# A change to a kernel

A Trainium2 kernel in raw Bass. Each change is traced through the code before it is run; then its result is given, and at the end why.

## The inputs

The reference program's inputs, by name, type and shape:

~~~text
L0_attn_x: float32 [2, 2048, 256]
L0_attn_w_attn: float32 [256, 768]
L0_attn_b_attn: float32 [768]
L0_attn_w_proj: float32 [256, 256]
L0_attn_b_proj: float32 [256]
L0_ffn_w_gate: float32 [704, 256]
L0_ffn_w_up: float32 [704, 256]
L0_ffn_w_down: float32 [256, 704]
L0_c: float32 [2, 256]
L0_wmod: float32 [256, 1536]
~~~

## The kernel

This version passes the check below. Parts that the changes do not touch are left out, as marked.

~~~python
import struct
from contextlib import ExitStack
import concourse.bass as bass
from concourse import mybir
F32 = mybir.dt.float32
BF16 = mybir.dt.bfloat16
U32 = mybir.dt.uint32
ALU = mybir.AluOpType
ACT = mybir.ActivationFunctionType
AX = mybir.AxisListType
P = 128
B, T, C = 2, 2048, 256
H = 16
HD = C // H
I = 704
QB = 16
NT = T // P
GT = 512
NG = T // GT
CT = C // P
QUAD = 4
NQUAD = B * H // QUAD
QC = QUAD * HD
EPS = 1e-5
NEG = -3.0e38
IW = [P] * (I // P) + [I % P]
WR = 88
WA = I // WR
TERMS = [(0, 0), (0, 1), (0, 2), (1, 0), (1, 1), (2, 0)]
KR = HD * len(TERMS)
# ... lines 31 to 34 left out
STRIP = 32
# ... lines 36 to 38 left out
BELOW = 1.0 - 2.0 ** -16
GROW = 1.0 + 2.0 ** -21
SHRINK = 1.0 - 2.0 ** -21
UP = 2.0 ** 22
FLOOR = 1.5 * UP
def need(eng, sem, value):
    if isinstance(value, int) and value < 1:
        return
    eng.wait_ge(sem, value)
# ... lines 48 to 52 left out
class Chain:
    def __init__(self, eng, sem, base=0):
        self.eng, self.sem, self.base, self.n = eng, sem, base, 0
    def __call__(self, ins, passed=None):
        ins.then_inc(self.sem, 1)
        self.n += 1
        if passed is not None:
            wait_apart(self.eng, self.sem, self.base + self.n, passed)
        else:
            self.eng.wait_ge(self.sem, self.base + self.n)
def block_kernel(nc, x, w_attn, b_attn, w_proj, b_proj, w_gate, w_up, w_down, c, wmod, out):
    qs_dram = nc.dram_tensor("q_parts", [3, B * C, T], BF16, kind="Internal").ap()
    ks_dram = nc.dram_tensor("k_parts", [3, B * C, T], BF16, kind="Internal").ap()
    v_dram = nc.dram_tensor("v_rows", [B, T, C], F32, kind="Internal").ap()
    y_dram = nc.dram_tensor("y_rows", [B, T, C], F32, kind="Internal").ap()
    neg_dram = nc.dram_tensor("neg_rows_dram", [NG, 3, QUAD, GT // P, P], BF16, kind="Internal").ap()
    with ExitStack() as keep:
        def sb(name, shape, dt=F32):
            return keep.enter_context(nc.sbuf_tensor(name, shape, dt))
        kept = dict(
# ... lines 73 to 79 stand in the diff
            v_out=[keep.enter_context(nc.semaphore(f"v_out{u}")) for u in range(2)],
            qk_in=[keep.enter_context(nc.semaphore(f"qk_in{j}")) for j in range(2)],
            banks=keep.enter_context(nc.psum_tensor("banks", [P, 8, 512], F32)),
        )
        with ExitStack() as ring:
# ... lines 85 to 91 stand in the diff
    wg = spare[0:WR, 0:size].rearrange("p (a c) -> p a c", c=C)
    wu = spare[0:WR, size:2 * size].rearrange("p (a c) -> p a c", c=C)
    wd = spare[:, 2 * size:2 * size + CT * I].rearrange("p (m i) -> p m i", i=I)
    return wg, wu, wd
def weight_pieces(kept):
    wg, wu, wd = raw_weights(kept)
# ... lines 98 to 116 stand in the diff
    TG = GT // P
    M = 2 * CT
    N = B * NG
    SCALE = HD ** -0.5
    ORDER = [("first", 0), ("first", 1), ("rest", 0), ("first", 2), ("rest", 1), ("first", 3), ("rest", 2), ("rest", 3)]
    with ExitStack() as ctx:
        def sb(name, shape, dt=F32):
            return ctx.enter_context(nc.sbuf_tensor(name, shape, dt))
        def sem(name):
            return ctx.enter_context(nc.semaphore(name))
        cc, ec = sb("cc", [P, CT, B]), sb("ec", [P, CT, B])
# ... lines 128 to 138 left out
        spare2 = kept["spare2"]
        parts = spare2[:, 0:6 * 1024].bitcast(BF16).rearrange("p (u m t n) -> p u m t n", u=2, m=M, t=3)
        vs = spare2[:, 6 * 1024:8 * 1024].rearrange("p (u t c) -> p u t c", u=2, t=TG)
        c_in, wm_in, wa_in, bias_in, misc_in = (sem(n) for n in ("c_in", "wm_in", "wa_in", "bias_in", "misc_in"))
        x_in = [sem(f"x_in{u}") for u in range(2)]
        zeroed, idents, consts = sem("zeroed"), sem("idents"), sem("consts")
        c_exp, c_silu, cols_mm, cols_ok = sem("c_exp"), sem("c_silu"), sem("cols_mm"), sem("cols_ok")
        bias_mm, bias_ok, wab_ok = sem("bias_mm"), sem("bias_ok"), sem("wab_ok")
        dve_own, pool_own = sem("dve_own"), sem("pool_own")
# ... lines 148 to 151 left out
        parts_out, v_out = kept["parts_out"], kept["v_out"]
# ... lines 153 to 155 left out
        def load_x(eng, n):
            b, i, u = where(n)
            eng.dma_start(xg[:, u, :, :], x[b, i * GT:(i + 1) * GT, :].rearrange("(t p) c -> p t c", p=P))\
               .then_inc(x_in[u], 16)
        @block.sync
        def _(sp):
            sp.dma_start(wm[:], wmod[:, 0:2 * C].rearrange("(t p) n -> p t n", p=P)).then_inc(wm_in, 16)
            load_x(sp, 0)
            sp.dma_start(wa[:], w_attn.rearrange("(t p) n -> p t n", p=P)).then_inc(wa_in, 16)
            sp.dma_start(bv_row[:], b_attn[2 * C:3 * C].rearrange("(a n) -> a n", a=1)).then_inc(bias_in, 16)
            sp.dma_start(bqk_in[:], b_attn[0:2 * C].rearrange("(m p) -> p m", p=P),
# ... lines 167 to 173 stand in the diff
                    sp.wait_ge(third_ok, M * n + m + 1)
                    dram = qs_dram if m < CT else ks_dram
                    row = b * C + (m % CT) * P
                    sp.dma_start(dram[:, row:row + P, i * GT:(i + 1) * GT].rearrange("t p n -> p t n"),
                                 parts[:, u, m, :, :]).then_inc(parts_out[u], 16)
                sp.wait_ge(v_ok, 2 * n + 2)
                sp.dma_start(v_dram[b, i * GT:(i + 1) * GT, :].rearrange("(t p) c -> p t c", p=P), vs[:, u, :, :])\
                  .then_inc(v_out[u], 16)
                if n == NG:
                    for w in range(2):
                        sp.wait_ge(parts_out[w], 16 * M * (NG // 2))
# ... lines 185 to 382 left out
def load_pieces(sp, kept, qs_dram, ks_dram, G, place, j, pieces):
    lo, hi = [(0, GT), (GT, T)][j]
    rows, heads = slice(G * QC, (G + 1) * QC), slice(place * QUAD, (place + 1) * QUAD)
    for r, side, t in pieces:
        dst, dram = ((kept["q_in"], qs_dram), (kept["k_in"], ks_dram))[side]
        sp.dma_start(dst[r * HD:(r + 1) * HD, heads, lo:hi],
                     dram[t, rows, lo:hi].rearrange("(h d) n -> d h n", d=HD)).then_inc(kept["qk_in"][j], 16)
STEPS = [(qb, kt) for qb in range(NG) for kt in range((qb + 1) * GT // P)]
UNITS = []
# ... lines 392 to 395 left out
            _n = GT // _keys
            UNITS += [(_qb, _t, (_h, _n), _j, _keys, _j == _qb) for _h in range(0, QUAD, _n)]
NS, NU, NP = len(STEPS), len(UNITS), 2 * len(STEPS)
# ... lines 399 to 410 stand in the diff
LOADS = {2 + i: (0, PIECES[4 * i:4 * i + 4]) for i in range(3)} | {6 + i: (1, PIECES[i:i + 1]) for i in range(12)}
TURN_AFTER, Y_AFTER = 6, 3
# ... lines 413 to 425 left out
def script(kind):
    if kind == "ramp":
# ... lines 428 to 430 left out
        for qb in range(2):
            last = order.index(("unit", (1, max(u for u in AHEAD if UNITS[u][0] == qb))))
            order.insert(last + TURN_AFTER, ("max", (1, qb)))
        return [[order] + [[]] * (SLOTS - 1)]
    at = []
# ... lines 436 to 439 left out
    wanted = []
    for place, (ahead, u) in at:
        events[place].append(("unit", (ahead, u)))
        if closes(u):
            wanted.append((place + TURN_AFTER, ("max", (ahead, UNITS[u][0]))))
# ... lines 445 to 450 stand in the diff
OWN_MAX = 4
def count(kind, whats):
    return sum(event[0] in whats for slots in script(kind) for events in slots for event in events)
# ... lines 454 to 460 stand in the diff
    return (G - 1) * of("middle") + (of("ramp") + of("first"))
def events_before(G):
# ... lines 463 to 469 stand in the diff
            return ctx.enter_context(nc.sbuf_tensor(name, shape, dt))
        def sem(name):
            return ctx.enter_context(nc.semaphore(name))
# ... lines 473 to 478 left out
        part_max = sb("part_max", [P, 2, QUAD, GT // P, NG])
        neg, rem = sb("neg", [P, 16]), sb("rem", [P, 16])
        neg3 = sb("neg3", [P, 3, 16], BF16)
# ... lines 482 to 506 stand in the diff
        masked = sem("masked")
        dve_own = sem("dve_own2")
        block = ctx.enter_context(nc.Block())
# ... lines 510 to 528 left out
        def sync_part(sp, G, place, kind):
            events = list(ring(G, kind))
            if kind == "ramp":
                sp.dma_start(wm, wmod[:, 2 * C:6 * C].rearrange("(t p) n -> p t n", p=P)).then_inc(wm_in, 16)
            if G + 1 == NG:
                for u in range(2):
                    sp.wait_ge(kept["parts_out"][u], 16 * 2 * CT * NG)
                    sp.wait_ge(kept["v_out"][u], 16 * NG)
            if kind in ("first", "middle"):
                load_v(sp, G + 1)
            for s in range(NS):
                if s in LOADS and kind in ("first", "middle"):
                    j, pieces = LOADS[s]
                    if pieces[0] == PIECES[0]:
                        wait_apart(sp, qk_in[j], 16 * len(PIECES) * (G + 1), passed)
                    wait_apart(sp, sT_mm, NP * G + 2 * s, passed)
                    load_pieces(sp, kept, qs_dram, ks_dram, G + 1, (place + 1) % BUFS, j, pieces)
                if s == RAW_AT and 1 <= G <= 3:
                    sp.wait_ge(mod_mm, 2 * B)
                    sp.wait_ge(sT_mm, NP * G + 2 * s)
                    w = (w_gate.rearrange("(a p) c -> p a c", p=WR), w_up.rearrange("(a p) c -> p a c", p=WR),
                         w_down.rearrange("(m p) i -> p m i", p=P))[G - 1]
                    sp.dma_start(raw_weights(kept)[G - 1], w).then_inc(raw_in, 16)
                for _, _, (what, which), n, _ in [e for e in events if e[0] == s]:
                    event_no = events_before(G) + n + 1
                    if what == "max":
                        ahead, qb = which
                        sp.wait_ge(ring_read, event_no)
                        sp.dma_start(neg_dram[qb].rearrange("k h t q -> (k h t) q"), neg_rows[:]).then_inc(neg_out, 16)
                        sp.wait_ge(neg_out, 16 * (NG * (G + ahead) + qb + 1))
                        sp.dma_start(q_in[KR:KRM, bass.ds((place + ahead) % BUFS * QUAD, QUAD), qb * GT:(qb + 1) * GT],
                                     neg_dram[qb].rearrange("k h t q -> k h (t q)")).then_inc(rows_in[qb], 16)
                    elif what == "y" and which < 0:
# ... lines 562 to 567 stand in the diff
            v = v_in[buf if s >= 0 else (buf - 1) % BUFS]
            mid = (lo + GT) // 2 if GT - lo > 2 * P else GT
            lo, hi = (lo, mid) if half == 0 else (mid, GT)
            if half == 0:
                if kt == 0:
                    if qb == 0:
                        pe.wait_ge(v_ok, G + 1)
                        pe.wait_ge(mod_ok, 2 * B)
# ... lines 576 to 593 left out
        def tensor_part(pe, G, buf, kind):
# ... lines 595 to 621 left out
            def scores(s, p):
# ... lines 623 to 627 left out
                for h in (2 * p, 2 * p + 1):
                    for c in STRIPS:
                        mm = pe.matmul(sT[c:c + STRIP, h, lo:GT], k_in[:, buf * QUAD + h, kt * P + c:kt * P + c + STRIP],
# ... lines 631 to 634 left out
            for s in range(1 if kind == "ramp" else NS):
                for k in range(SLOTS):
                    for _, _, (what, which), n, bank in [e for e in events if e[:2] == (s, k)]:
# ... lines 638 to 640 left out
                        if what == "unit":
                            max_unit(*which, bank)
                        elif what == "max":
                            ahead, qb = which
# ... lines 645 to 650 stand in the diff
                        if k < 2:
                            scores(s, k)
                        elif s or kind != "first":
                            values(pe, G, buf, s - 1, k - 2)
        def finish_y(dve, chain, G, qb, event_no, bank):
            dve.wait_ge(ring_read, event_no)
            dve.wait_ge(y_turned, NG * G + qb + 1)
            o = banks[:, bank, :].rearrange("p (t h d) -> p t h d", t=4, h=QUAD)
            chain(dve.reciprocal(rsum[:], o[:, :, :, HD]))
            need(dve, y_out[qb % 2], 16 * (2 * G + qb // 2))
# ... lines 661 to 667 stand in the diff
                    if what == "unit":
                        ahead, u = which
                        qb, t, (h0, nh), j, keys, _ = UNITS[u]
                        dve.wait_ge(sQ_mm, NU * (G + ahead) + u + 1)
                        dve.reduce_max(part_max[:, qb % 2, h0:h0 + nh, t, j:j + 1],
                                       banks[:, bank, 0:nh * keys].rearrange("p (h k) -> p h k", h=nh),
                                       AX.X).then_inc(ring_read, 1)
                        if closes(u):
                            dve.wait_ge(ring_read, events_before(G) + n + 1)
# ... lines 677 to 682 left out
                            dve.tensor_tensor(neg3[:, 2, :], rem[:], neg3[:, 1, :], ALU.subtract).then_inc(neg_ok, 1)
                    elif what == "max":
                        ahead, qb = which
# ... lines 686 to 741 stand in the diff
                chain(dve.tensor_scalar(flip[:], mod[:, :, k, :], 0.0, 2.0, ALU.is_ge, ALU.mult))
                chain(dve.scalar_tensor_tensor(out=mod[:, :, k, :], in0=mod[:, :, k, :], scalar=-1.0,
                                               in1=mod[:, :, k, :], op0=ALU.mult, op1=ALU.max))
# ... lines 745 to 751 stand in the diff
            need(act, y_turned, NG * G + qb)
            act.activation(o_sb[:], o_ps, ACT.Copy).then_inc(o_ok, 1)
        def scalar_part(act, G, kind):
            for s, (qb, kt) in enumerate(STEPS):
                lo = max(0, kt * P - qb * GT)
                for p in range(2):
# ... lines 758 to 765 stand in the diff
                    take_o(act, G, qb - 1)
        def quads(eng, body):
# ... lines 768 to 771 left out
        LAST = NQUAD - 1
# ... lines 773 to 775 left out
        def _(sp):
            load_v(sp, 0)
# ... lines 778 to 789 stand in the diff
                pool.memset(v_in[i][:, :, :, HD:2 * HD], 1.0).then_inc(consts, 1)
            pool.wait_ge(consts, BUFS)
# ... lines 792 to 795 left out
            def part(G, buf, kind):
                for s, (qb, kt) in enumerate(STEPS):
                    if kt >= 4 * qb:
                        lo = kt * P - qb * GT
                        diagonal = probs[:, s % 2, :, lo:lo + P]
                        wait_apart(pool, exp_ok, NP * G + 2 * s + 2, passed)
                        pool.affine_select(out=diagonal, in_=diagonal, compare_op=ALU.is_ge, fill=0.0, base=0,
# ... lines 803 to 827 stand in the diff
            for i in range(2 * B):
                act.wait_ge(mod_mm, i + 1)
                act.activation(mod[:, i // 2, 2 * (i % 2):2 * (i % 2) + 2, :].rearrange("p a c -> p (a c)"), o_ps,
                               ACT.Copy).then_inc(mod_ok, 1)
# ... lines 832 to 834 left out
        def _(dve):
# ... lines 836 to 840 left out
        def _(pe):
# ... lines 842 to 849 left out
def ffn_phase(nc, kept, x, y_dram, out):
    banks, identf, mod = kept["banks"], kept["identf"], kept["mod"]
    NTILE = B * NT
# ... lines 853 to 855 left out
    HI = I // 2
    NK = len(IW)
    with ExitStack() as ctx:
        def sb(name, shape, dt=F32):
            return ctx.enter_context(nc.sbuf_tensor(name, shape, dt))
# ... lines 861 to 874 stand in the diff
        xn1, big1, xk1 = (sb(f"{k}_q1", [P, 2, C]) for k in ("xn", "big", "xk"))
        xn2, big2, xk2 = (sb(f"{k}_q2", [P, 2, I]) for k in ("xn", "big", "xk"))
        hqT = sb("hqT", [P, 2, CT, P])
# ... lines 878 to 888 stand in the diff
        q2 = {k: sem(f"{k}_2") for k in ("scaled", "normed", "magic", "rounded", "quantised")}
# ... lines 890 to 893 left out
        dve_own, pool_own = sem("dve_own3"), sem("pool_own3")
# ... lines 895 to 903 left out
        def tile(s, par, lag):
            n = s - lag
            if isinstance(s, int) and not 0 <= n < NTILE:
                return None
            return n, (par - lag) % 2
        def turn(n, b):
            return (n - b) // 2 + 1
        def x2_of(n):
            return x2[:, bass.ds(n, 1), :].rearrange("p a c -> p (a c)")
        def blocks(ap):
            return ap.rearrange("p (a b) -> p a b", b=QB)
        def spread(ap, nb):
            return ap.unsqueeze(2).to_broadcast([P, nb, QB])
# ... lines 917 to 926 stand in the diff
                    sp.dma_start(xt[:, b, :], x[b, bass.ds(jx * P, P), :]).then_inc(x_in[b], 16)
                if (t := tile(s, par, 7)):
# ... lines 929 to 937 left out
            for s in range(NTILE, NTILE + STAGES):
                step(s, s % 2, s // 2)
            for b in range(2):
# ... lines 941 to 957 stand in the diff
                    pool.wait_ge(q2["scaled"], n + 1)
# ... lines 959 to 964 stand in the diff
                    wait_apart(pool, moments, n + 1, passed)
                    pool.tensor_scalar(rstd[:, b:b + 1], mv[:, b, 1:2], EPS, None, ALU.add).then_inc(pool_own, 1)
# ... lines 967 to 969 left out
                if (t := tile(s, par, 5)):
                    n, b = t
                    pool.wait_ge(q2["rounded"], n + 1)
                    pool.tensor_tensor(blocks(act_in[:, b, 0:I]), blocks(xk2[:, b, :]), spread(sc2[:, b, :], NB2),
                                       ALU.mult).then_inc(q2["quantised"], 1)
            run(pool, step)
        @block.vector
        def _(dve):
# ... lines 978 to 982 left out
            def step(s, par):
                chain = Chain(dve, dve_own, before(s))
                early, norm, old, late = tile(s, par, 2), tile(s, par, 3), tile(s, par, 5), tile(s, par, 4)
# ... lines 986 to 992 stand in the diff
                    dve.wait_ge(down_mm, n + 1)
                    need(dve, out_done[b], 16 * (turn(n, b) - 1))
                    dve.tensor_tensor(ot[:, b, :], banks[:, 7, 0:C], x2_of(n), ALU.add).then_inc(out_ok, 1)
# ... lines 996 to 1031 left out
                if late:
# ... lines 1033 to 1036 left out
                    dve.tensor_tensor(act_in[:, b, 0:I].rearrange("p (a n) -> p a n", a=2),
                                      gate[:, b, :].rearrange("p (a n) -> p a n", a=2),
                                      banks[:, 4:6, 0:HI], ALU.mult).then_inc(h_ok, 1)
                    dve.wait_ge(h_ok, n + 1)
                    need(dve, q2["quantised"], n - 1)
                    chain(dve.tensor_reduce(am2[:, b, :], blocks(act_in[:, b, 0:I]), AX.X, ALU.max,
                                            apply_absolute_value=True))
# ... lines 1044 to 1053 stand in the diff
            def step(s, par):
                if (t := tile(s, par, 1)):
# ... lines 1056 to 1060 left out
                if (t := tile(s, par, 5)):
                    n, b = t
                    act.wait_ge(q2["normed"], n + 1)
# ... lines 1064 to 1076 left out
                if (t := tile(s, par, 6)):
# ... lines 1078 to 1083 left out
                    act.activation(h2T[:, 4:NK, :], banks[:, 2:4, HI:HI + P], ACT.Copy).then_inc(h2Tb_ok, 1)
                if (t := tile(s, par, 3)):
                    n, b = t
                    act.wait_ge(hqT_mm, n + 1)
# ... lines 1088 to 1099 stand in the diff
            def step(s, par):
                if (t := tile(s, par, 4)):
                    n, b = t
                    pe.wait_ge(hqT_ok, n + 1)
                    for wT, bank, free, done in ((wgT, 2, silu_ok, gate_mm), (wuT, 4, h_ok, up_mm)):
                        need(pe, free, n)
                        for a in range(2):
                            for k in range(CT):
                                mm = pe.matmul(banks[:, bank + a, 0:HI], hqT[:, b, k, :],
                                               wT[:, k, a * HI:(a + 1) * HI], start=(k == 0), stop=(k == CT - 1))
                        mm.then_inc(done, 1)
                if (t := tile(s, par, 6)):
# ... lines 1112 to 1114 left out
                    for k in range(4):
                        tr = pe.transpose(banks[:, 6, k * P:(k + 1) * P], act_in[:, b, k * P:(k + 1) * P], identf[:])
                    tr.then_inc(h2Ta_mm, 1)
                    need(pe, silu_ok, min(s - 3, NTILE) if isinstance(s, int) else s - 3)
                    need(pe, h2Tb_ok, n)
                    for k in range(4, NK):
                        tr = pe.transpose(banks[:, k - 2, HI:HI + P], act_in[:, b, k * P:(k + 1) * P], identf[:])
                    tr.then_inc(h2Tb_mm, 1)
                if (t := tile(s, par, 1)):
# ... lines 1124 to 1135 stand in the diff
                    need(pe, hqT_ok, n)
                    need(pe, yT_ok, min(s, NTILE) if isinstance(s, int) else s)
                    for k in range(CT):
                        tr = pe.transpose(banks[:, 0, C + k * P:C + (k + 1) * P], hn[:, b, k * P:(k + 1) * P], identf[:])
                    tr.then_inc(hqT_mm, 1)
# ... lines 1141 to 1148 stand in the diff
                        if k == 4:
                            pe.wait_ge(h2Tb_ok, n + 1)
                        mm = pe.matmul(banks[:, 7, 0:C], h2T[0:w, k, :], wdT_g[0:w, b, k, :],
                                       start=(k == 0), stop=(k == NK - 1))
                    mm.then_inc(down_mm, 1)
                if (t := tile(s, par, 0)):
                    n, b = t
                    pe.wait_ge(y_in[b], 16 * turn(n, b))
                    need(pe, yT_ok, n)
                    need(pe, hqT_ok, min(s - 2, NTILE) if isinstance(s, int) else s - 2)
# ... lines 1159 to 1171 stand in the diff
_OUTS = [((B, T, C), 'float32')]
def kernel(**inputs):
# ... lines 1174 to 1179 left out
    for name in _INS:
        a = _np.ascontiguousarray(inputs[name])
        arrays[f"in_{name}"] = a
        args.append(nc.dram_tensor(f"in_{name}", a.shape, _mybir.dt.from_np(a.dtype), kind="ExternalInput").ap())
    for i, (shape, dtype) in enumerate(_OUTS):
        dt = _mybir.dt.from_np(_np.dtype(dtype))
        args.append(nc.dram_tensor(f"out_{i}", shape, dt, kind="ExternalOutput").ap())
# ... lines 1187 to 1189 left out
~~~

## The check

Each version is built for the chip and then run in the instruction-level simulator with its race detector on. The run must end, and the outputs must be finite and agree with the reference within bounds. A version can fail by a data race, a semaphore race, a deadlock, NaN or inf, wrong values, a read of memory that it has not written, or a refusal by the build. The simulator fills memory that was never written with NaN and refuses most reads of bytes that still belong to an earlier tile. The race detector takes semaphore waits and drains, with what follows from them, as order. Queue order serves between TensorE's matmuls and transposes, except in the row-tile case below; on another engine it does not order a compute instruction's write after an earlier compute instruction's read, whatever the distance. It also counts as data races, when nothing orders them, two engines on one PSUM bank and 32-partition quadrant, reads included; two matmuls from different row tiles of one tiling mode into one bank and quadrant; and two Pool instructions in which different Q7 cores both read or both write the same 16 partitions, the cores being counted from each operand's start partition. A wait on an engine's compute instruction covers its earlier compute instructions. Most reads of SBUF or PSUM bytes last written under another tensor's name are refused, padding included.

## Change 1, to the kernel above

~~~diff
--- before.py
+++ after.py
@@ -73,7 +73,12 @@
             identf=sb("identf", [P, P]), identb=sb("identb", [P, P], BF16),
             mask_q=sb("mask_q", [P, P], BF16),
             sc=sb("sc", [P, CT, B]), mod=sb("mod", [P, B, 4, C]),
-            wproj=sb("wproj", [P, CT, C]), brow=sb("brow", [1, C]), gab3=sb("gab3", [3, B, C], BF16),
+            wproj=sb("wproj", [P, CT, C]), wproj_g=sb("wproj_g", [P, B, CT, C]),
+            bias=sb("bias", [P, C]), gab=sb("gab", [P, B, C]),
+            xt=sb("xt", [P, 2, C]), yt=sb("yt", [P, 2, C]),
+            y_in=[keep.enter_context(nc.semaphore(f"y_in{i}")) for i in range(2)],
+            x_in=[keep.enter_context(nc.semaphore(f"x_in3{i}")) for i in range(2)],
+            y_out=[keep.enter_context(nc.semaphore(f"y_out{i}")) for i in range(2)],
             nhalf=sb("nhalf", [P, 4]),
             spare=sb("spare", [P, SPARE]), spare2=sb("spare2", [P, 8 * 1024]),
             parts_out=[keep.enter_context(nc.semaphore(f"parts_out{u}")) for u in range(2)],
@@ -85,7 +90,7 @@
             kept["q_in"] = ring.enter_context(nc.sbuf_tensor("q_in", [KRM, BUFS * QUAD, T], BF16))
             kept["k_in"] = ring.enter_context(nc.sbuf_tensor("k_in", [KRM, BUFS * QUAD, T], BF16))
             front_phase(nc, kept, x, w_attn, b_attn, w_proj, b_proj, c, wmod, qs_dram, ks_dram, v_dram)
-            attention_phase(nc, kept, wmod, w_gate, w_up, w_down, qs_dram, ks_dram, v_dram, y_dram, neg_dram)
+            attention_phase(nc, kept, x, wmod, w_gate, w_up, w_down, qs_dram, ks_dram, v_dram, y_dram, neg_dram)
         ffn_phase(nc, kept, x, y_dram, out)
 def raw_weights(kept):
     spare, size = kept["spare"], WA * C
@@ -98,19 +103,31 @@
     half = WA // 2
     pieces = [(WR, w[:, half * a:half * (a + 1), :].rearrange("p a c -> p (a c)")) for w in (wg, wu) for a in range(2)]
     return pieces + [(P, wd[:, m, :]) for m in range(CT)]
-def weight_moves(kept, wgT, wuT, wdT):
+def turned_weights(kept):
+    spare2, size, full = kept["spare2"], CT * I, len(IW)
+    wdT_g = spare2[:, 0:B * full * C].rearrange("p (b k c) -> p b k c", b=B, k=full)
+    at = B * full * C + 18 * 64
+    wgT = spare2[:, at:at + size].rearrange("p (k i) -> p k i", k=CT)
+    wuT = spare2[:, at + size:at + 2 * size].rearrange("p (k i) -> p k i", k=CT)
+    return wgT, wuT, wdT_g
+def weight_moves(kept):
     wg, wu, wd = raw_weights(kept)
+    wgT, wuT, wdT_g = turned_weights(kept)
     half, full, moves = WA // 2, len(IW) - 1, []
     for w, wT in ((wg, wgT), (wu, wuT)):
         for a in range(2):
             for k in range(CT):
                 src = [(w[:, half * a + j, k * P:(k + 1) * P], j * WR, WR) for j in range(half)]
-                moves.append((P, src, half * WR, wT[:, k, half * WR * a:half * WR * (a + 1)]))
+                moves.append((P, src, half * WR, [(wT[:, k, half * WR * a:half * WR * (a + 1)], None)]))
     for m in range(CT):
         src = [(wd[:, m, k * P:(k + 1) * P], k * P, P) for k in range(4)]
-        moves.append((P, src, 512, wdT[:, 0:4, m * P:(m + 1) * P]))
-        moves.append((P, [(wd[:, m, 4 * P:5 * P], 0, P)], P, wdT[:, 4, m * P:(m + 1) * P]))
-        moves.append((IW[full], [(wd[:, m, full * P:I], 0, P)], P, wdT[0:IW[full], full, m * P:(m + 1) * P]))
+        cols = slice(m * P, (m + 1) * P)
+        gate = [kept["mod"][:, b, 3, cols] for b in range(B)]
+        moves.append((P, src, 512, [(wdT_g[:, b, 0:4, cols], gate[b].unsqueeze(1).to_broadcast([P, 4, P]))
+                                    for b in range(B)]))
+        moves.append((P, [(wd[:, m, 4 * P:5 * P], 0, P)], P, [(wdT_g[:, b, 4, cols], gate[b]) for b in range(B)]))
+        moves.append((IW[full], [(wd[:, m, full * P:I], 0, P)], P,
+                      [(wdT_g[0:IW[full], b, full, cols], gate[b][0:IW[full]]) for b in range(B)]))
     return moves
 def front_phase(nc, kept, x, w_attn, b_attn, w_proj, b_proj, c, wmod, qs_dram, ks_dram, v_dram):
     banks, identf, identb, sc = kept["banks"], kept["identf"], kept["identb"], kept["sc"]
@@ -167,7 +184,7 @@
                          allow_slow_non_contiguous=True).then_inc(bias_in, 16)
             load_x(sp, 1)
             sp.dma_start(kept["wproj"][:], w_proj.rearrange("(t p) n -> p t n", p=P)).then_inc(misc_in, 16)
-            sp.dma_start(kept["brow"][:], b_proj.rearrange("(a n) -> a n", a=1)).then_inc(misc_in, 16)
+            sp.dma_start(kept["bias"][:], b_proj.rearrange("(a n) -> a n", a=1).to_broadcast([P, C])).then_inc(misc_in, 16)
             for n in range(N):
                 b, i, u = where(n)
                 for m in range(M):
@@ -399,12 +416,11 @@
 SLOTS = 4
 MOD_AT = [30, 38, 46, 54]
 RAW_AT = 24
-SCALE_AT = {3: 0, 9: 1, 11: 2, 14: 3, 20: 4, 22: 5}
-NORM_AT = {4: 0, 12: 1, 13: 2, 16: 3, 24: 4, 25: 5}
-BIG_AT = {5: 0, 13: 1, 15: 2, 17: 3, 25: 4, 27: 5}
-ROUND_AT = {6: 0, 14: 1, 16: 2, 18: 3, 26: 4, 28: 5}
-BACK_AT = {7: 0, 15: 1, 17: 2, 19: 3, 27: 4, 29: 5}
-GATES_AT, ROW_AT = 30, 32
+SCALE_QUADS, PIECE_QUADS = (3, 4), (4, 5)
+SCALE_AT = {10: 0, 18: 1, 34: 2}
+PIECE_AT = {12: [0], 24: [1, 2]}
+GATES_AT = 24
+MOVE_FROM, MOVES = 26, 2 * 2 * CT + 3 * CT
 AHEAD = [u for u in range(NU) if UNITS[u][0] < 2 or (UNITS[u][0] == 2 and UNITS[u][1] < 3)]
 BEHIND = [u for u in range(NU) if u not in AHEAD]
 HALF = 20
@@ -445,6 +461,8 @@
     for qb in range(-1 if kind != "first" else 0, NG - 1):
         last = -1 if qb < 0 else max(s for s in range(NS) if STEPS[s][0] == qb)
         wanted.append(((last + Y_AFTER) * SLOTS, ("y", qb)))
+    if kind == "last":
+        wanted += [(MOVE_FROM * SLOTS + 3 * i, ("move", i)) for i in range(MOVES)]
     for place, event in sorted(wanted):
         events[min(place, NS * SLOTS - 1)].append(event)
     return [events[s * SLOTS:(s + 1) * SLOTS] for s in range(NS)]
@@ -454,7 +472,7 @@
 def own_links(kind):
     return count(kind, ("y",)) + OWN_MAX * sum(event[0] == "unit" and closes(event[1][1]) for slots in script(kind)
                                                for events in slots for event in events)
-ANY = ("unit", "max", "y")
+ANY = ("unit", "max", "y", "move")
 def before(G, of):
     if isinstance(G, int) and G < 1:
         return 0 if G < 0 else of("ramp")
@@ -463,7 +481,7 @@
     return before(G, lambda kind: count(kind, ANY))
 def links(G):
     return before(G, own_links)
-def attention_phase(nc, kept, wmod, w_gate, w_up, w_down, qs_dram, ks_dram, v_dram, y_dram, neg_dram):
+def attention_phase(nc, kept, x, wmod, w_gate, w_up, w_down, qs_dram, ks_dram, v_dram, y_dram, neg_dram):
     banks, identf, identb = kept["banks"], kept["identf"], kept["identb"]
     with ExitStack() as ctx:
         def sb(name, shape, dt=F32):
@@ -482,25 +500,26 @@
         neg_rows = sb("neg_rows", [48, P], BF16)
         rsum = sb("rsum", [P, 4, QUAD])
         ys = sb("ys", [P, 2, 4, QUAD, HD])
-        gab, gab_parts = sb("gab", [1, B, C]), sb("gab_parts", [1, 3, B, C], BF16)
         mod, sc = kept["mod"], kept["sc"]
         wm = kept["spare"][:, 0:CT * 4 * C].rearrange("p (t n) -> p t n", t=CT)
         flip = sb("flip", [P, B, C])
         pieces = weight_pieces(kept)
-        wide = kept["spare2"][:, 0:6 * 1024].rearrange("p (i k n) -> p i k n", i=2, k=3)
-        small = kept["spare2"][:, 6 * 1024:6 * 1024 + 18 * 64].rearrange("p (i k n) -> p i k n", i=6, k=3)
+        wide = kept["spare2"][:, 0:3 * 1024].rearrange("p (k n) -> p k n", k=3)
+        small = kept["spare2"][:, 3 * 1024:3 * 1024 + 18 * 64].rearrange("p (i k n) -> p i k n", i=6, k=3)
+        moves = weight_moves(kept)
+        assert len(moves) == MOVES
         sT = banks[:, 0:4, :]
         RING = {False: [4, 5, 7], True: [4, 5, 7, 0, 1, 2, 3]}
         o_ps = banks[:, 6, :]
         consts = sem("consts2")
-        gab_own, gab_ok, gab_in = sem("gab_own"), sem("gab_ok"), sem("gab_in")
         wm_in, mod_mm, mod_ok, gates_ok = sem("wm_in2"), sem("mod_mm"), sem("mod_ok"), sem("gates_ok")
-        raw_in, prep_own = sem("raw_in"), sem("prep_own")
-        scaled, normed, magic, rounded, quantised = (sem(n) for n in ("scaled", "normed", "magic", "rounded", "quantised"))
+        raw_in, scaled, quantised, wt_mm = sem("raw_in"), sem("scaled"), sem("quantised"), sem("wt_mm")
+        scale_own, piece_own = sem("scale_own"), sem("piece_own")
+        gates_own = sem("gates_own")
         v_here, v_ok = sem("v_here"), sem("v_ok2")
         neg_out = sem("neg_out")
         rows_in = [sem(f"rows_in{q}") for q in range(NG)]
-        y_out = [sem(f"y_out{i}") for i in range(2)]
+        y_out = kept["y_out"]
         sT_mm, exp_ok, pv_mm, o_ok = sem("sT_mm"), sem("exp_ok"), sem("pv_mm"), sem("o_ok")
         sQ_mm, neg_ok = sem("sQ_mm"), sem("neg_ok")
         neg_turned, y_turned, ring_read = sem("neg_turned"), sem("y_turned"), sem("ring_read")
@@ -562,6 +581,11 @@
                         sync_y(sp, G - 1, NG - 1, event_no)
                     elif what == "y":
                         sync_y(sp, G, which, event_no)
+                    if kind == "last" and (what, which) == ("y", NG - 2):
+                        sp.wait_ge(y_out[0], 16 * (2 * LAST + 1))
+                        for b in range(B):
+                            sp.dma_start(kept["yt"][:, b, :], y_dram[b, 0:P, :]).then_inc(kept["y_in"][b], 16)
+                            sp.dma_start(kept["xt"][:, b, :], x[b, 0:P, :]).then_inc(kept["x_in"][b], 16)
         def values(pe, G, buf, s, half):
             qb, kt = STEPS[s]
             lo = max(0, kt * P - qb * GT)
@@ -645,6 +669,12 @@
                             wait_apart(pe, neg_ok, NG * (G + ahead) + qb + 1, passed)
                             pe.transpose(banks[:, bank, :].bitcast(BF16)[0:48, 0:P],
                                          neg3[:].rearrange("p a b -> p (a b)"), identb[:]).then_inc(neg_turned, 1)
+                        elif what == "move":
+                            if which == 0:
+                                pe.wait_ge(quantised, len(pieces))
+                            for part, at, w in moves[which][1]:
+                                tr = pe.transpose(banks[0:moves[which][0], bank, at:at + w], part, identf[0:w, 0:w])
+                            tr.then_inc(wt_mm, 1)
                         else:
                             turn_y(pe, NG * G + which, bank)
                     if kind != "ramp":
@@ -661,7 +691,7 @@
             dve.tensor_tensor(ys[:, qb % 2, :, :, :], o[:, :, :, 0:HD],
                               rsum[:].unsqueeze(3).to_broadcast([P, 4, QUAD, HD]), ALU.mult).then_inc(ring_read, 1)
         def vector_part(dve, G, kind):
-            chain, own = Chain(dve, dve_own, links(G)), Chain(dve, prep_own)
+            chain = Chain(dve, dve_own, links(G))
             events = list(ring(G, kind))
             for s in range(1 if kind == "ramp" else NS):
                 for _, _, (what, which), n, bank in [e for e in events if e[0] == s]:
@@ -686,56 +716,60 @@
                         dve.wait_ge(neg_turned, NG * (G + ahead) + qb + 1)
                         need(dve, neg_out, 16 * (NG * (G + ahead) + qb))
                         dve.tensor_copy(neg_rows[:], banks[:, bank, :].bitcast(BF16)[0:48, 0:P]).then_inc(ring_read, 1)
+                    elif what == "move":
+                        rows, _, width, copies = moves[which]
+                        dve.wait_ge(wt_mm, which + 1)
+                        if which == 0:
+                            dve.wait_ge(gates_ok, 2)
+                        for dst, gate in copies:
+                            turned = banks[0:rows, bank, 0:width]
+                            if dst.ndim == 3:
+                                turned = turned.rearrange("p (k n) -> p k n", n=P)
+                            if gate is None:
+                                ins = dve.tensor_scalar(dst, turned, SHRINK * SHRINK, None, ALU.mult)
+                            else:
+                                ins = dve.scalar_tensor_tensor(out=dst, in0=turned, scalar=SHRINK * SHRINK, in1=gate,
+                                                               op0=ALU.mult, op1=ALU.mult)
+                        ins.then_inc(ring_read, 1)
                     elif which < 0:
                         finish_y(dve, chain, G - 1, NG - 1, events_before(G) + n, bank)
                     else:
                         finish_y(dve, chain, G, which, events_before(G) + n, bank)
-                if kind == "last":
-                    if s in ROUND_AT:
-                        weight_round(dve, own, ROUND_AT[s])
-                    if s in SCALE_AT:
-                        weight_scale(dve, own, SCALE_AT[s])
-                    if s == GATES_AT:
-                        gates(dve, own)
+                if kind == "last" and s == GATES_AT:
+                    gates(dve)
+                if G in SCALE_QUADS and s in SCALE_AT:
+                    weight_scale(dve, SCALE_AT[s] + len(pieces) // 2 * (G - SCALE_QUADS[0]))
             assert chain.n == own_links(kind)
+        def blocks(ap):
+            return ap.rearrange("p (a b) -> p a b", b=QB)
         def piece(i):
             rows, src = pieces[i]
-            nb = src.shape[1] // QB
-            xn, big, xk = (wide[0:rows, i % 2, k, 0:nb * QB] for k in range(3))
-            am, scale, inv = (small[0:rows, i, k, 0:nb] for k in range(3))
-            return src, nb, xn, big, xk, am, scale, inv
-        def blocks(ap):
-            return ap.rearrange("p (a b) -> p a b", b=QB)
-        def widen(ap):
-            return ap.unsqueeze(2).to_broadcast([ap.shape[0], ap.shape[1], QB])
-        def weight_scale(dve, chain, i):
-            src, nb, xn, big, xk, am, scale, inv = piece(i)
-            dve.wait_ge(raw_in, 48)
+            n = src.shape[1]
+            return src, [small[0:rows, i, k, 0:n // QB] for k in range(3)], [wide[0:rows, k, 0:n] for k in range(3)]
+        def weight_scale(dve, i):
+            src, (am, scale, inv), _ = piece(i)
+            chain = Chain(dve, scale_own, 2 * i)
+            if i == 0:
+                for u in range(2):
+                    dve.wait_ge(kept["parts_out"][u], 16 * 2 * CT * NG)
+                    dve.wait_ge(kept["v_out"][u], 16 * NG)
+            dve.wait_ge(raw_in, 16 * (i // 2 + 1))
             chain(dve.tensor_reduce(am, blocks(src), AX.X, ALU.max, apply_absolute_value=True))
             chain(dve.tensor_scalar(scale, am, GROW / 6.0, 1e-12 * GROW, ALU.mult, ALU.max))
             dve.reciprocal(inv, scale).then_inc(scaled, 1)
-        def weight_normalise(pool, i):
-            src, nb, xn, big, xk, am, scale, inv = piece(i)
+        def weight_piece(pool, chain, i):
+            src, (am, scale, inv), (xn, top, xk) = piece(i)
+            def widen(ap):
+                return ap.unsqueeze(2).to_broadcast([ap.shape[0], ap.shape[1], QB])
             pool.wait_ge(scaled, i + 1)
-            need(pool, rounded, i - 1)
-            pool.tensor_tensor(blocks(xn), blocks(src), widen(inv), ALU.mult).then_inc(normed, 1)
-        def weight_big(act, i):
-            src, nb, xn, big, xk, am, scale, inv = piece(i)
-            act.wait_ge(normed, i + 1)
-            need(act, rounded, i - 1)
-            act.activation(big, xn, ACT.Abs, scale=UP * BELOW).then_inc(magic, 1)
-        def weight_round(dve, chain, i):
-            src, nb, xn, big, xk, am, scale, inv = piece(i)
-            dve.wait_ge(magic, i + 1)
-            need(dve, quantised, i - 1)
-            chain(dve.scalar_tensor_tensor(out=xk, in0=big, scalar=FLOOR, in1=xn, op0=ALU.max, op1=ALU.subtract))
-            dve.scalar_tensor_tensor(out=xk, in0=big, scalar=FLOOR, in1=xk, op0=ALU.max, op1=ALU.subtract)\
-               .then_inc(rounded, 1)
-        def weight_back(pool, i):
-            src, nb, xn, big, xk, am, scale, inv = piece(i)
-            pool.wait_ge(rounded, i + 1)
+            chain(pool.tensor_tensor(blocks(xn), blocks(src), widen(inv), ALU.mult))
+            chain(pool.tensor_scalar(top, xn, UP * BELOW, FLOOR, ALU.mult, ALU.abs_max))
+            chain(pool.tensor_tensor(xk, top, xn, ALU.subtract))
+            chain(pool.tensor_tensor(xk, top, xk, ALU.subtract))
             pool.tensor_tensor(blocks(src), blocks(xk), widen(scale), ALU.mult).then_inc(quantised, 1)
-        def gates(dve, chain):
+            pool.wait_ge(quantised, i + 1)
+        def gates(dve):
+            chain = Chain(dve, gates_own)
             dve.wait_ge(mod_ok, 2 * B)
             dve.tensor_scalar(mod[:, :, 2, :], mod[:, :, 2, :], 1.0, None, ALU.add)
             for k in (0, 3):
@@ -745,7 +779,10 @@
                 chain(dve.tensor_scalar(mod[:, :, k, :], mod[:, :, k, :], 0.25, None, ALU.max))
                 dve.scalar_tensor_tensor(out=mod[:, :, k, :], in0=flip[:], scalar=1.0, in1=mod[:, :, k, :],
                                          op0=ALU.subtract, op1=ALU.mult).then_inc(gates_ok, 1)
-                dve.wait_ge(gates_ok, 1 if k == 0 else 2)
+            dve.wait_ge(gates_ok, 2)
+            for b in range(B):
+                dve.tensor_tensor(kept["wproj_g"][:, b, :, :], kept["wproj"][:],
+                                  mod[:, b, 0, :].unsqueeze(1).to_broadcast([P, CT, C]), ALU.mult)
         def take_o(act, G, qb):
             ends = NS * G + (qb + 1) * (qb + 2) * 2
             act.wait_ge(pv_mm, ends)
@@ -758,8 +795,6 @@
                     act.wait_ge(sT_mm, NP * G + 2 * s + p + 1)
                     act.activation(probs[:, s % 2, 2 * p:2 * p + 2, lo:GT], sT[:, 2 * p:2 * p + 2, lo:GT], ACT.Exp)\
                        .then_inc(exp_ok, 1)
-                if kind == "last" and s in BIG_AT:
-                    weight_big(act, BIG_AT[s])
                 if s == 0 and kind != "first":
                     take_o(act, G - 1, NG - 1)
                 if s and kt == 0:
@@ -778,12 +813,6 @@
             sync_part(sp, -1, BUFS - 1, "ramp")
             quads(sp, lambda G, place, kind: sync_part(sp, G, place, kind))
             sync_y(sp, LAST, NG - 1, events_before(LAST) + LAST_EVENTS + 1)
-            sp.wait_ge(gab_ok, 1)
-            for t in range(3):
-                sp.dma_start(kept["gab3"][t:t + 1, :, :], gab_parts[:, t, :, :]).then_inc(gab_in, 16)
-            sp.wait_ge(gab_in, 48)
-            for y in y_out:
-                sp.wait_ge(y, 16 * NQUAD * NG // 2)
         @block.gpsimd
         def _(pool):
             for i in range(BUFS):
@@ -803,25 +832,19 @@
                                            pattern=[[0, QUAD], [1, P]], channel_multiplier=-1).then_inc(masked, 1)
                     if s == 4 and kind != "last":
                         spread(G + 1, (buf + 1) % BUFS)
-                    if kind == "last":
-                        if s in BACK_AT:
-                            weight_back(pool, BACK_AT[s])
-                        if s in NORM_AT:
-                            weight_normalise(pool, NORM_AT[s])
-                        if s == ROW_AT:
-                            add_row()
+                    if G in PIECE_QUADS and s in PIECE_AT:
+                        if G == PIECE_QUADS[0] and s == min(PIECE_AT):
+                            for u in range(2):
+                                pool.wait_ge(kept["parts_out"][u], 16 * 2 * CT * NG)
+                                pool.wait_ge(kept["v_out"][u], 16 * NG)
+                        for i in PIECE_AT[s]:
+                            weight_piece(pool, piece_chain, i + len(pieces) // 2 * (G - PIECE_QUADS[0]))
+                    if kind == "last" and s == GATES_AT + 3:
+                        pool.wait_ge(gates_ok, 1)
+                        pool.tensor_tensor(kept["gab"][:], mod[:, :, 0, :],
+                                           kept["bias"][:].unsqueeze(1).to_broadcast([P, B, C]), ALU.mult)
             spread(0, 0)
-            def add_row():
-                gate_a = mod[0:1, :, 0, :]
-                row = kept["brow"][:].unsqueeze(1).to_broadcast([1, B, C])
-                chain = Chain(pool, gab_own)
-                pool.wait_ge(gates_ok, 1)
-                chain(pool.tensor_tensor(gab[:], gate_a, row, ALU.mult))
-                chain(pool.tensor_copy(gab_parts[:, 0, :, :], gab[:]))
-                chain(pool.tensor_tensor(gab[:], gab[:], gab_parts[:, 0, :, :], ALU.subtract))
-                chain(pool.tensor_copy(gab_parts[:, 1, :, :], gab[:]))
-                pool.tensor_tensor(gab_parts[:, 2, :, :], gab[:], gab_parts[:, 1, :, :], ALU.subtract)\
-                    .then_inc(gab_ok, 1)
+            piece_chain = Chain(pool, piece_own)
             quads(pool, part)
         @block.scalar
         def _(act):
@@ -861,14 +884,12 @@
         def sem(name):
             return ctx.enter_context(nc.semaphore(name))
         passed = sem("passed")
-        xt, yt = sb("xt", [P, 2, C]), sb("yt", [P, 2, C])
+        xt, yt = kept["xt"], kept["yt"]
         yT = sb("yT", [P, CT, P])
         x2 = sb("x2", [P, NTILE, C])
         stats, mv, rstd = sb("stats3", [P, 2, 6]), sb("mv3", [P, 2, 2]), sb("rstd3", [P, 2])
-        ones3 = sb("ones3", [3, P], BF16)
-        wgT, wuT, wdT = sb("wgT", [P, CT, I]), sb("wuT", [P, CT, I]), sb("wdT", [P, NK, C])
-        moves = weight_moves(kept, wgT, wuT, wdT)
-        wproj_g, wdT_g = sb("wproj_g", [P, B, CT, C]), sb("wdT_g", [P, B, NK, C])
+        wgT, wuT, wdT_g = turned_weights(kept)
+        wproj_g, gab = kept["wproj_g"], kept["gab"]
         hn = sb("hn3", [P, 2, C])
         am1, inv1, sc1 = (sb(f"{k}_q1", [P, 2, NB1]) for k in ("am", "inv", "sc"))
         am2, inv2, sc2 = (sb(f"{k}_q2", [P, 2, NB2]) for k in ("am", "inv", "sc"))
@@ -878,11 +899,9 @@
         gate, act_in = sb("gate", [P, 2, I]), sb("act_in", [P, 2, NK * P])
         h2T = sb("h2T", [P, NK, P])
         ot = sb("ot", [P, 2, C])
-        y_in = [sem(f"y_in{i}") for i in range(2)]
-        x_in = [sem(f"x_in3{i}") for i in range(2)]
+        y_in, x_in, y_out, x_biased = kept["y_in"], kept["x_in"], kept["y_out"], sem("x_biased")
         out_done = [sem(f"out_done{i}") for i in range(2)]
-        folded_proj, folded_down, consts = sem("folded_proj"), sem("folded_down"), sem("consts3")
-        wt_mm, wt_copied = sem("wt_mm"), sem("wt_copied")
+        consts = sem("consts3")
         yT_mm, yT_ok, proj_mm, x2_ok = sem("yT_mm"), sem("yT_ok"), sem("proj_mm"), sem("x2_ok")
         moments, rstd_ok = sem("moments3"), sem("rstd_ok3")
         q1 = {k: sem(f"{k}_1") for k in ("normed", "magic", "quantised")}
@@ -917,10 +936,15 @@
         @block.sync
         def _(sp):
             def step(s, par, j):
-                if not isinstance(s, int) or s < NTILE:
+                if not isinstance(s, int) or 2 <= s < NTILE:
                     need(sp, yT_mm, s - 1)
+                    if isinstance(s, int):
+                        sp.wait_ge(y_out[0], 16 * (2 * NQUAD - 1))
+                    if isinstance(s, int) and s >= 8:
+                        for y in y_out:
+                            sp.wait_ge(y, 16 * 2 * NQUAD)
                     sp.dma_start(yt[:, par, :], y_dram[par, bass.ds(j * P, P), :]).then_inc(y_in[par], 16)
-                if (t := tile(s, par, 1)):
+                if (t := tile(s, par, 1)) and not (isinstance(s, int) and t[0] < 2):
                     n, b = t
                     need(sp, x2_ok, n - 1)
                     jx = j if b == 0 else j - 1
@@ -941,17 +965,8 @@
                 sp.wait_ge(out_done[b], 16 * NT)
         @block.gpsimd
         def _(pool):
-            pool.memset(ones3[:], 1.0).then_inc(consts, 1)
             for b in range(2):
                 pool.memset(act_in[:, b, I:NK * P], 0.0).then_inc(consts, 1)
-            pool.wait_ge(wt_copied, len(moves))
-            for b in range(B):
-                full = NK - 1
-                pool.tensor_tensor(wdT_g[:, b, 0:full, :], wdT[:, 0:full, :],
-                                   mod[:, b, 3, :].unsqueeze(1).to_broadcast([P, full, C]), ALU.mult)\
-                    .then_inc(folded_down, 1)
-                pool.tensor_tensor(wdT_g[0:IW[full], b, full, :], wdT[0:IW[full], full, :],
-                                   mod[0:IW[full], b, 3, :], ALU.mult).then_inc(folded_down, 1)
             def step(s, par):
                 if (t := tile(s, par, 5)):
                     n, b = t
@@ -959,6 +974,10 @@
                     need(pool, q2["rounded"], n - 1)
                     pool.tensor_tensor(blocks(xn2[:, b, :]), blocks(act_in[:, b, 0:I]), spread(inv2[:, b, :], NB2),
                                        ALU.mult).then_inc(q2["normed"], 1)
+                if (t := tile(s, par, 1)):
+                    n, b = t
+                    pool.wait_ge(x_in[b], 16 * turn(n, b))
+                    pool.tensor_tensor(xt[:, b, :], xt[:, b, :], gab[:, b, :], ALU.add).then_inc(x_biased, 1)
                 if (t := tile(s, par, 2)):
                     n, b = t
                     need(pool, q1["normed"], n - 1)
@@ -986,7 +1005,7 @@
                 if early:
                     n, b = early
                     dve.wait_ge(proj_mm, n + 1)
-                    dve.wait_ge(x_in[b], 16 * turn(n, b))
+                    dve.wait_ge(x_biased, n + 1)
                     dve.tensor_tensor(x2_of(n), banks[:, 1, 0:C], xt[:, b, :], ALU.add).then_inc(x2_ok, 1)
                 if (t := tile(s, par, 7)):
                     n, b = t
@@ -1044,10 +1063,6 @@
                     chain(dve.tensor_scalar(sc2[:, b, :], am2[:, b, :], GROW / 6.0, 1e-12 * GROW, ALU.mult, ALU.max))
                     dve.reciprocal(inv2[:, b, :], sc2[:, b, :]).then_inc(q2["scaled"], 1)
                 assert chain.n == (before(s + 1) - before(s) if isinstance(s, int) else sum(OWN.values()))
-            for b in range(B):
-                dve.tensor_tensor(wproj_g[:, b, :, :], kept["wproj"][:],
-                                  mod[:, b, 0, :].unsqueeze(1).to_broadcast([P, CT, C]), ALU.mult)\
-                   .then_inc(folded_proj, 1)
             run(dve, step)
         @block.scalar
         def _(act):
@@ -1088,12 +1103,6 @@
                     need(act, up_mm, n - 1)
                     act.activation(hqT[:, b, :, :], banks[:, 0, C:2 * C].rearrange("p (k n) -> p k n", n=P), ACT.Copy)\
                        .then_inc(hqT_ok, 1)
-            for i, (rows, _, width, dst) in enumerate(moves):
-                act.wait_ge(wt_mm, i + 1)
-                turned = banks[0:rows, 4 + i % 4, 0:width]
-                if dst.ndim == 3:
-                    turned = turned.rearrange("p (k n) -> p k n", n=P)
-                act.activation(dst, turned, ACT.Copy, scale=SHRINK * SHRINK).then_inc(wt_copied, 1)
             run(act, step)
         @block.tensor
         def _(pe):
@@ -1124,12 +1133,10 @@
                     n, b = t
                     pe.wait_ge(yT_ok, n + 1)
                     need(pe, x2_ok, n)
-                    if isinstance(n, int) and n < B:
-                        pe.wait_ge(folded_proj, n + 1)
                     for k in range(CT):
-                        pe.matmul(banks[:, 1, 0:C], yT[:, k, :], wproj_g[:, b, k, :], start=(k == 0), stop=False)
-                    pe.matmul(banks[:, 1, 0:C], ones3[:], kept["gab3"][:, b, :], start=False, stop=True)\
-                      .then_inc(proj_mm, 1)
+                        mm = pe.matmul(banks[:, 1, 0:C], yT[:, k, :], wproj_g[:, b, k, :], start=(k == 0),
+                                       stop=(k == CT - 1))
+                    mm.then_inc(proj_mm, 1)
                 if (t := tile(s, par, 3)):
                     n, b = t
                     pe.wait_ge(q1["quantised"], n + 1)
@@ -1141,8 +1148,6 @@
                 if (t := tile(s, par, 6)):
                     n, b = t
                     need(pe, out_ok, n)
-                    if isinstance(n, int) and n < B:
-                        pe.wait_ge(folded_down, 2 * (n + 1))
                     for k, w in enumerate(IW):
                         if k == 0:
                             pe.wait_ge(h2Ta_ok, n + 1)
@@ -1159,13 +1164,7 @@
                     for k in range(CT):
                         tr = pe.transpose(banks[:, 0, k * P:(k + 1) * P], yt[:, b, k * P:(k + 1) * P], identf[:])
                     tr.then_inc(yT_mm, 1)
-            for i, (rows, sources, _, _) in enumerate(moves):
-                need(pe, wt_copied, i - 3)
-                for part, at, w in sources:
-                    t = pe.transpose(banks[0:rows, 4 + i % 4, at:at + w], part, identf[0:w, 0:w])
-                t.then_inc(wt_mm, 1)
-            pe.wait_ge(consts, 3)
-            pe.wait_ge(wt_copied, len(moves))
+            pe.wait_ge(consts, 2)
             run(pe, step)
 _INS = ['L0_attn_x', 'L0_attn_w_attn', 'L0_attn_b_attn', 'L0_attn_w_proj', 'L0_attn_b_proj', 'L0_ffn_w_gate',
         'L0_ffn_w_up', 'L0_ffn_w_down', 'L0_c', 'L0_wmod']
~~~

### Trace

1. The diff, in order.
- `kept` gains `wproj_g`, `bias`, `gab`, `xt`, `yt` and semaphores `y_in`, `x_in`, `y_out`; `brow` and `gab3` go.
- `turned_weights` puts `wdT_g`, `wgT`, `wuT` in `spare2`; `weight_moves` folds the gates into the copies.
- The front phase loads `bias` broadcast to 128 partitions.
- The weight schedule constants change, and a "move" ring event is added in the last quad.
- `wide` loses its double index and `small` shifts.
- SP preloads `yt` and `xt`; PE and DVE get move branches; `weight_scale` (DVE) and `weight_piece` (Pool) replace the five helpers.
- `gates` loses its in-loop wait and gains the `wproj_g` multiply.
- SP's tail waits go; Pool writes `gab`.
- In the ffn phase, loads for tiles 0 and 1 are skipped, Pool adds `gab` into `xt`, and the folding, the bias matmul and the moves are gone.

2. `spare2` layout, in fp32 per partition. `wdT_g` takes B*6*256 = 3072, so 0:3072. `small` takes 3072:4224. `at` = 3072 + 1152 = 4224, with `wgT` 4224:5632 and `wuT` 5632:7040, under 8192. `wide` is 3*1024 and coincides with `wdT_g`. Could a move overwrite `wide` while Pool uses it? PE's move 0 runs `pe.wait_ge(quantised, len(pieces))` (6), and DVE then waits `wt_mm`, so the writes follow the last Pool read.

3. Moves: 2*2*2 + 3*2 = 14 = `MOVES`. Places run 26*4 = 104 up to 104 + 39 = 143, below 160. Each move's last DVE instruction increments `ring_read` once, and `ANY` counts moves, so event numbering matches. Widths are 4*88 = 352, 512, 128, 128: each fits one bank. The gate is SBUF and the turned block PSUM, so there is one PSUM input per DVE instruction. Move 0 waits `gates_ok` 2; gates are issued at s = 24, before s = 26, on the same DVE queue, so no cycle appears.

4. Does a piece wait for a scale that comes later? Scales 0, 1, 2 run at quad 3 (s = 10, 18, 34) and 3, 4, 5 at quad 4. Pieces 0, 1, 2 run at quad 4 and 3, 4, 5 at quad 5. Every piece follows its scale by a quad, and `wide` reuse is held by `pool.wait_ge(quantised, i + 1)` at each piece's end. `top` with `ALU.abs_max` gives max(|x|*UP*BELOW, FLOOR), the old Abs followed by max. No stall or wrong value shows there.

5. `dve.wait_ge(raw_in, 16 * (i // 2 + 1))`: piece 0 waits 16, piece 2 waits 32, piece 4 waits 48, where formerly every piece waited 48. The three DMAs are issued at quads 1, 2, 3, s = 24, all on `raw_in`. Does anything make DMA 1 land before DMA 2 is issued? SP waits `mod_mm` and `sT_mm` there, neither tied to `raw_in`. The Trainium skill's DMA page says that two in-flight DMAs on one semaphore can together fill a partial count. So the value 16 is formally attainable from parts of both. DMAs 1 and 2 are a quad apart in issue, and so are 2 and 3. This stays open as a possible semaphore race, dependent on how DMA increments from one queue are treated.

6. `y_out` preload. SP waits `y_out[0] >= 16*(2*LAST+1)` = 240. Increments on parity 0 alternate qb 0 and qb 2 per quad, and `need(dve, y_out[qb % 2], 16 * (2 * G + qb // 2))` keeps each one behind its predecessor, so 240 means quad 7's qb 0 has landed. Rows 0:128 lie in qb 0. In the ffn phase s = 2..7 read rows 128:512 (j = 1..3), still qb 0, with the wait 16*15. From s = 8 (j = 4) integer steps wait for 256 on both. How many leading steps are integers stands in omitted lines, so this point carries no verdict.

7. `xt`: Pool waits `x_in[b]` at `16*turn(n,b)`, adds, and increments `x_biased`; DVE waits `x_biased >= n+1`. The next load into the slot waits `x2_ok >= n-1`, which covers tile n-2's Pool add through DVE. `wproj_g` and `gab` are written before the attention block ends and read in the next block. Pool waits `gates_ok >= 1` for gate 0, and column 0 of `mod` is not written again.

8. `gates`. Body for k = 0, then k = 3: `chain(dve.tensor_scalar(flip[:], mod[:, :, k, :], ...))` writes `flip`; two chained operations rewrite `mod[:, :, k, :]`; then `dve.scalar_tensor_tensor(out=mod[:, :, k, :], in0=flip[:], ...).then_inc(gates_ok, 1)` reads `flip`. The old code followed with `dve.wait_ge(gates_ok, 1 if k == 0 else 2)` inside the loop. The new code has `dve.wait_ge(gates_ok, 2)` only after the loop.

9. Does anything else hold the second write of `flip` behind the first read? Run it: k = 0 gives chain counts 1, 2, 3, each waited; the last operation reads all of `flip` and increments `gates_ok` to 1 with no wait. The next DVE instruction is k = 3's `tensor_scalar` writing all of `flip`; its chain wait for 4 comes after it is issued. The chain's earlier wait for 3 covers only operations before the reader. `flip` is one buffer, `[P, B, C]`, same bytes both times. The check says queue order on an engine other than TensorE does not order a write after an earlier read, at any distance. Nothing orders this pair, on any schedule.

10. Remaining part of `gates`: `wproj_g` reads gate 0 after `gates_ok >= 2`, which is sound. The first `mod[:, :, 2, :]` addition touches a separate column, read only later.

11. Weighing: the `flip` write-after-read in `gates` is certain, since the removed in-loop wait was its only order. The `raw_in` partial counts would be reached earlier, but depend on whether separated DMAs on one queue count as interchangeable; that is the second candidate. The likely outcome is a data race on `flip`, between the final operation of k = 0 and the first of k = 3.

Verdict before the run: it fails with a data race (chance of passing: 6 in 100).

### Result

The version was refused by the build.

~~~text
AssertionError: tensor_scalar on nc.gpsimd: op0=mult and op1=abs_max must each be one of bypass, add, subtract, mult, max, min, is_equal, is_gt, is_ge, is_le, is_lt, the Pool engine's TENSOR_SCALAR op set (neuron-cc: NCC_IXCG966 "Instruction engine check failed (Pool)"; a bit-vector op pair is a Vector-engine-only form there, NCC_IBIR766). not_equal and the bit-vector ops run on nc.vector.tensor_scalar; divide, pow, mod and abs_max on neither engine's tensor_scalar
  line 848, in _: quads(pool, part)
  line 805, in quads: body(G, G % BUFS, "middle")
  line 841, in part: weight_piece(pool, piece_chain, i + len(pieces) // 2 * (G - PIECE_QUADS[0]))
  line 766, in weight_piece: chain(pool.tensor_scalar(top, xn, UP * BELOW, FLOOR, ALU.mult, ALU.abs_max))
~~~

## Trying a fix

The build refuses `pool.tensor_scalar(top, xn, UP * BELOW, FLOOR, ALU.mult, ALU.abs_max)`, line 848 through 766: `abs_max` is outside Pool's TENSOR_SCALAR set. The change moved the Abs step from ScalarE to Pool with that operator; step 4 checked only its value. This repair forms max(|a|, FLOOR), a = xn * UP * BELOW, on Pool: max(a, FLOOR) - (min(a, -FLOOR) + FLOOR), using allowed operators and the free `xk`. Both differences are exact in fp32 for the values here, so rounding stays. No other printed Pool call has the operator. Two later faults stand behind the refusal and are mended too: the wait missing between the two uses of `flip` (step 9), and `raw_in` counts that two DMAs can fill together (step 5), cured by ordering the DMAs.

~~~diff
--- before.py
+++ after.py
@@ -568,4 +568,5 @@
                     w = (w_gate.rearrange("(a p) c -> p a c", p=WR), w_up.rearrange("(a p) c -> p a c", p=WR),
                          w_down.rearrange("(m p) i -> p m i", p=P))[G - 1]
+                    need(sp, raw_in, 16 * (G - 1))
                     sp.dma_start(raw_weights(kept)[G - 1], w).then_inc(raw_in, 16)
                 for _, _, (what, which), n, _ in [e for e in events if e[0] == s]:
@@ -764,5 +765,8 @@
             pool.wait_ge(scaled, i + 1)
             chain(pool.tensor_tensor(blocks(xn), blocks(src), widen(inv), ALU.mult))
-            chain(pool.tensor_scalar(top, xn, UP * BELOW, FLOOR, ALU.mult, ALU.abs_max))
+            chain(pool.tensor_scalar(top, xn, UP * BELOW, FLOOR, ALU.mult, ALU.max))
+            chain(pool.tensor_scalar(xk, xn, UP * BELOW, -FLOOR, ALU.mult, ALU.min))
+            chain(pool.tensor_scalar(xk, xk, FLOOR, None, ALU.add))
+            chain(pool.tensor_tensor(top, top, xk, ALU.subtract))
             chain(pool.tensor_tensor(xk, top, xn, ALU.subtract))
             chain(pool.tensor_tensor(xk, top, xk, ALU.subtract))
@@ -780,5 +784,5 @@
                 dve.scalar_tensor_tensor(out=mod[:, :, k, :], in0=flip[:], scalar=1.0, in1=mod[:, :, k, :],
                                          op0=ALU.subtract, op1=ALU.mult).then_inc(gates_ok, 1)
-            dve.wait_ge(gates_ok, 2)
+                dve.wait_ge(gates_ok, 1 if k == 0 else 2)
             for b in range(B):
                 dve.tensor_tensor(kept["wproj_g"][:, b, :, :], kept["wproj"][:],
~~~

The new Pool calls use only mult, max, min, add and subtract, in forms the operator list or printed Pool lines show. `piece_chain` counts its own links, and no printed assertion fixes its total. Each `raw_in` DMA now waits for an earlier one issued a quad before, so no cycle arises, and `flip` is ordered again. The risk left is a further fault hidden by the refusal, in the moves, the preload or the tensor-space total. Chance of passing: 68 in 100.

The patched version passed the check.

The run confirms that Pool accepts the new operators and that the outputs agree; the patched version was not run on a chip. The patch cures the refusal and keeps the pieces on Pool, giving up the single fused instruction and any overlap between `raw_in` DMAs. No run tested the `flip` and `raw_in` hunks alone, so "two later faults" rests on the rules. "Each `raw_in` DMA" is too wide: at G = 1 `need` skips the wait.

## Why change 1 failed

What decides is which ALU operators the engine's `tensor_scalar` accepts, a rule the build applies to each instruction; no schedule or semaphore value enters. Moving the instruction to VectorE unchanged would not have helped, since the message excludes the operator there too. Before the change ScalarE took the absolute value as an `ACT.Abs` activation and VectorE applied the max, so no `tensor_scalar` needed the operator.

On a chip. The build refuses this version, so no program exists and nothing reaches a chip.

The trace in hindsight. Step 4 met the deciding line and passed it: it judged the value of `ALU.abs_max` and never asked whether Pool accepts it. Step 3 checked operand memories for the moves, but no step checked the operators of the new Pool instruction. The diff gave a sign: the removed `act.activation(big, xn, ACT.Abs, scale=UP * BELOW)` took the absolute value on ScalarE.

Steps 8 and 9 hold by the check's rule: the rewrite of `flip` for k = 3 had no order behind its read for k = 0. The build stopped before that could be run, so the outcome that step 11 names, a data race on `flip`, was not the one that came. The patched version has the wait inside the loop again.

Step 5 left the `raw_in` counts open. On `raw_in`, where every increment is a DMA's 16, one that a wait did not count is safe only if ordered after the wait or after the counted increments, and nothing printed orders the second DMA after either. The patched version has each later DMA wait for the earlier ones.

To carry over. When a change fuses two steps or moves them to Pool, check each ALU op of the new `tensor_scalar` against that engine's op set before tracing order. A build refusal comes ahead of any race the run would report.
